# A change to a kernel

A Trainium2 kernel in Tile for eight cores. Each change is traced through the code before it is run; then its result is given, and at the end why.

## The inputs

From the reference program:

~~~python
kernel_name = 'mk_xattn_seq_d2_seqx_r8_c1c2a3'
~~~

The reference program's inputs, by name, type and shape, before any split over the cores:

~~~text
x: bfloat16 [128, 64, 160]
ctx_2048: bfloat16 [128, 64, 256]
L0_xattn_Wq: bfloat16 [160, 160]
L0_xattn_Wk: bfloat16 [160, 256]
L0_xattn_Wv: bfloat16 [160, 256]
L0_xattn_Wk_ip: bfloat16 [160, 256]
L0_xattn_Wv_ip: bfloat16 [160, 256]
L0_xattn_Wo: bfloat16 [160, 160]
L0_xattn_bo: bfloat16 [160]
L1_xattn_a1_wq: bfloat16 [160, 1280]
L1_xattn_a1_wk: bfloat16 [160, 1280]
L1_xattn_a1_wv: bfloat16 [160, 1280]
L1_xattn_a1_wo: bfloat16 [1280, 160]
L1_xattn_a1_bo: bfloat16 [160]
L1_xattn_a2_wq: bfloat16 [160, 1280]
L1_xattn_a2_wk: bfloat16 [256, 1280]
L1_xattn_a2_wv: bfloat16 [256, 1280]
L1_xattn_a2_wo: bfloat16 [1280, 160]
L1_xattn_a2_bo: bfloat16 [160]
L1_xattn_ff_w1: bfloat16 [160, 1280]
L1_xattn_ff_b1: bfloat16 [1280]
L1_xattn_ff_w2: bfloat16 [640, 160]
L1_xattn_ff_b2: bfloat16 [160]
L1_xattn_ln1_g: bfloat16 [160]
L1_xattn_ln1_b: bfloat16 [160]
L1_xattn_ln2_g: bfloat16 [160]
L1_xattn_ln2_b: bfloat16 [160]
L1_xattn_ln3_g: bfloat16 [160]
L1_xattn_ln3_b: bfloat16 [160]
~~~

## The kernel

This version passes the check below.

~~~python
import ml_dtypes
import numpy as np
from concourse import bass, mybir
BF = mybir.dt.bfloat16
F32 = mybir.dt.float32
I32 = mybir.dt.int32
AF = mybir.ActivationFunctionType
ALU = mybir.AluOpType
NT = 8
G = 2
TPG = NT // G
GT = TPG * 128
SHIFT = (30.0, 40.0, 50.0)
ZLO, ZHI = 1e-32, 1e35
TINY = 2.0**-126
NGOOD = 1024
VH = ((0, 8), (8, 16), (16, 20))
def input_shard_spec():
    return {
        "x": (("core_a", "core_b", "hbm"), None, None),
        "ctx_2048": (("core_a", "core_b", "hbm"), None, None),
    }
def kernel(tc, ins, outs):
    nc = tc.nc
    out = outs[0]
    W = {k.replace("L1_xattn_", ""): v for k, v in ins.items()}
    pools = [
        tc.tile_pool(name="const", bufs=1),
        tc.tile_pool(name="work", bufs=2),
        tc.tile_pool(name="small", bufs=4),
        tc.tile_pool(name="vp", bufs=3),
        tc.tile_pool(name="qk", bufs=5),
        tc.tile_pool(name="t2k", bufs=7),
        tc.tile_pool(name="psum", bufs=8, space=bass.MemoryType.PSUM),
    ]
    const, work, small, vp, qk, t2k, psum = [p.__enter__() for p in pools]
    load = {"act": 0.0, "dve": 0.0}
    def ps_f32():
        return psum.tile([128, 512], F32, tag="ps", name="ps")
    def ps_bf():
        return psum.tile([128, 1024], BF, tag="ps", name="ps")
    def ca(n):
        load["act"] += n * 0.833 + 60
    def cd(n, r=1.0):
        load["dve"] += n * 1.042 / r + 68
    def evac(o, i, n, bf=False):
        a = load["act"] + n * 0.833 + 60
        d = load["dve"] + n * 1.042 / (2 if bf else 1) + 68
        if a <= d:
            nc.scalar.copy(o, i)
            load["act"] = a
        else:
            nc.vector.tensor_copy(out=o, in_=i)
            load["dve"] = d
    ident_d = nc.inline_tensor(np.eye(128, dtype=ml_dtypes.bfloat16), name="ident_c")
    mk = np.zeros((128, 22), np.float32)
    for p in range(128):
        mk[p, (p % 32) // 8] = 1.0
        mk[p, 6 + p // 8] = 1.0
        for v in range(2):
            mk[p, 4 + v] = float((p % 32) // 8 == 2 * ((p // 32) % 2) + v)
    mask_d = nc.inline_tensor(mk, name="mask_c")
    nc.scalar.preload_act_table_set("natural_log_exp_and_others")
    ident = const.tile([128, 128], BF, name="ident")
    mask = const.tile([128, 22], F32, name="mask")
    xf = W["x"][:].rearrange("b s c -> (b s) c").rearrange("(p t) c -> t p c", t=128)
    cf = W["ctx_2048"][:].rearrange("b s c -> (b s) c").rearrange("(p t) c -> t p c", t=128)
    w0 = {}
    cin = [t2k.tile([128, TPG, 256], BF, name="cin", tag="t2k") for g in range(G)]
    xin = [const.tile([128, TPG, 160], BF, name=f"xin{g}") for g in range(G)]
    for nm, kk in (("Wk", 256), ("Wq", 160), ("Wv", 256), ("Wo", 160)):
        w0[nm] = work.tile([128, 2, 256], BF, name="raw" + nm, tag="gt", bufs=4)
    nc.sync.dma_start(out=ident[:], in_=ident_d[:])
    nc.sync.dma_start(out=cin[0][:], in_=cf[:, 0:TPG])
    for nm in ("Wk", "Wq", "Wv", "Wo"):
        nc.scalar.dma_start(out=w0[nm][0:80, :, 0 : W["L0_xattn_" + nm].shape[1]], in_=W["L0_xattn_" + nm][:].rearrange("(k p) c -> p k c", p=80))
    nc.sync.dma_start(out=xin[0][:], in_=xf[:, 0:TPG])
    nc.sync.dma_start(out=mask[:], in_=mask_d[:])
    nc.sync.dma_start(out=cin[1][:], in_=cf[:, TPG:NT])
    nc.sync.dma_start(out=xin[1][:], in_=xf[:, TPG:NT])
    vec = const.tile([16, 256], BF, name="vec")
    nc.vector.memset(vec[:].bitcast(F32), 0.0)
    def bcast_row(nm):
        t = const.tile([128, 160], BF, name="bc_" + nm)
        nc.gpsimd.dma_start(t[:], W[nm][:].unsqueeze(0).broadcast_to([128, 160]))
        return t
    b_o0 = bcast_row("L0_xattn_bo")
    def load_w160(nm, n):
        t = const.tile([128, n], BF, name="w_" + nm)
        nc.sync.dma_start(out=t[:], in_=W[nm][0:128, :])
        if nm == "a1_wv":
            u = const.tile([128, 512], BF, name="wt_" + nm)
            for r, (h0, h1) in enumerate(VH):
                nc.sync.dma_start(out=u[32 * r : 32 * r + 32, 0 : (h1 - h0) * 64], in_=W[nm][128:160, h0 * 64 : h1 * 64])
            return t, u
        u = const.tile([128, 3, 128], BF, name="wt_" + nm)
        for r in range(4):
            nc.sync.dma_start(out=u[32 * r : 32 * r + 32, 0 : (13 - r) // 4, :],
                              in_=W[nm][128:160, :].rearrange("p (c n) -> p c n", n=128)[:, r:10:4, :])
        return t, u
    def load_w256(nm, n):
        t = const.tile([128, 2, n], BF, name="w_" + nm)
        nc.sync.dma_start(out=t[:], in_=W[nm][:].rearrange("(k p) n -> p k n", p=128))
        return t
    def load_wo(nm):
        t = const.tile([128, 10, 160], BF, name="w_" + nm)
        nc.sync.dma_start(out=t[:], in_=W[nm][:].rearrange("(k p) n -> p k n", p=128))
        return t
    for i, nm in enumerate(("ln1_g", "ln1_b", "ln2_g", "ln2_b", "ln3_g", "ln3_b")):
        nc.gpsimd.dma_start(vec[i : i + 1, 0:160], W[nm][:].unsqueeze(0))
        nc.gpsimd.dma_start(
            vec[i : i + 1, 160:256].rearrange("o (r c) -> o r c", r=3),
            W[nm][128:160].unsqueeze(0).unsqueeze(0).broadcast_to([1, 3, 32]),
        )
    nc.gpsimd.dma_start(vec[6:16, 0:128], W["ff_b1"][:].rearrange("(r c) -> r c", r=10))
    wk2 = load_w256("a2_wk", 1280)
    wv2 = load_w256("a2_wv", 1280)
    wq1 = load_w160("a1_wq", 1280)
    wk1 = load_w160("a1_wk", 1280)
    wv1 = load_w160("a1_wv", 1280)
    b_a1 = bcast_row("a1_bo")
    b_a2 = bcast_row("a2_bo")
    b_f2 = bcast_row("ff_b2")
    wo1 = load_wo("a1_wo")
    wq2 = load_w160("a2_wq", 1280)
    wo2 = load_wo("a2_wo")
    wf1 = load_w160("ff_w1", 1280)
    wf2 = const.tile([128, 5, 160], BF, name="wf2")
    nc.sync.dma_start(out=wf2[:], in_=W["ff_w2"][:].rearrange("(k p) n -> p k n", p=128))
    v0blk = const.tile([128, NT * 2, 10, 18], BF, name="v0blk")
    nc.vector.memset(v0blk[:].bitcast(F32), 0.0)
    nc.vector.memset(v0blk[0:64, :, :, 8:9], 1.0)
    nc.vector.memset(v0blk[64:128, :, :, 17:18], 1.0)
    NPT = 6
    ptb = [const.tile([128, 8, 128], BF, name=f"ptb{i}") for i in range(NPT)]
    for t in ptb:
        nc.gpsimd.memset(t[:], TINY)
    ptn = [0]
    vcol = const.tile([128, 32], F32, name="vcol")
    def wT(nm, nk):
        t = const.tile([128, nk, 256], BF, name="T" + nm)
        raw = w0[nm]
        width = W["L0_xattn_" + nm].shape[1]
        ps = ps_bf()
        for k in range(nk):
            kw = min(128, width - 128 * k)
            for b in range(2):
                nc.tensor.transpose(ps[0:kw, k * 256 + 80 * b : k * 256 + 80 * b + 80], raw[0:80, b, 128 * k : 128 * k + kw], ident[0:80, 0:80])
        for k in range(nk):
            kw = min(128, width - 128 * k)
            if kw < 128:
                nc.vector.memset(t[:, k, :].bitcast(F32), 0.0)
            nc.vector.tensor_copy(out=t[0:kw, k, 0:160], in_=ps[0:kw, k * 256 : k * 256 + 160])
            nc.vector.tensor_copy(
                out=t[0:kw, k, 160:256].rearrange("p (r c) -> p r c", r=3),
                in_=ps[0:kw, k * 256 + 128 : k * 256 + 160].unsqueeze(1).broadcast_to([kw, 3, 32]),
            )
        return t
    xres = const.tile([128, NT, 160], F32, name="xres")
    good = const.tile([128, 6], F32, name="good")
    gtot = const.tile([128, 1], F32, name="gtot")
    gsum = const.tile([128, 2], BF, name="gsum")
    evf = const.tile([128, 8, 2], BF, name="evf")
    ones = const.tile([128, 1], F32, name="ones")
    nc.gpsimd.memset(ones[:], 1.0)
    rzall = const.tile([128, 3, NT, 20], F32, name="rzall")
    y = xin
    perm = const.tile([128, 2, 192], BF, name="perm")
    nc.gpsimd.memset(perm[:].bitcast(F32), 0.0)
    for sh in range(2):
        nc.gpsimd.tensor_copy(out=perm[:, sh, 64:128], in_=ident[:, sh:128:2])
    ctxT = [const.tile([128, 2, GT], BF, name=f"ctxT{g}") for g in range(G)]
    T0 = {}
    st = [dict() for _ in range(G)]
    def ln_a(g, li, bias, pr, newton=False):
        d = st[g]
        if pr == 0:
            d[("nh", li)] = t2k.tile([128, TPG, 256], BF, name="nh", tag="t2k")
            if li == 3:
                d["xb"] = t2k.tile([128, TPG, 256], BF, name="xb", tag="t2k")
        nh = d[("nh", li)]
        mv = small.tile([128, 2, 2], F32, name="mv")
        for k in range(2):
            sx = small.tile([128, 6], F32, name="st")
            nc.vector.bn_stats(out=sx[:], in_=xres[:, g * TPG + 2 * pr + k, :])
            nc.vector.bn_aggr(out=mv[:, k, :], in_=sx[:])
            cd(160)
            cd(10)
        rstd = small.tile([128, 2], F32, name="rstd")
        if newton:
            ve = small.tile([128, 2], F32, name="ve")
            ta = small.tile([128, 2], F32, name="ta")
            nc.vector.tensor_scalar(out=ve[:], in0=mv[:, :, 1], scalar1=1e-5, scalar2=None, op0=ALU.add)
            nc.vector.tensor_scalar(out=ta[:].bitcast(I32), in0=ve[:].bitcast(I32), scalar1=1, scalar2=None, op0=ALU.logical_shift_right)
            nc.vector.tensor_scalar(out=rstd[:].bitcast(I32), in0=ta[:].bitcast(I32), scalar1=-1, scalar2=0x5F3759DF, op0=ALU.mult, op1=ALU.add)
            for _ in range(3):
                nc.vector.tensor_tensor(out=ta[:], in0=rstd[:], in1=rstd[:], op=ALU.mult)
                nc.vector.scalar_tensor_tensor(out=ta[:], in0=ta[:], scalar=-0.5, in1=ve[:], op0=ALU.mult, op1=ALU.mult)
                nc.vector.scalar_tensor_tensor(out=rstd[:], in0=ta[:], scalar=1.5, in1=rstd[:], op0=ALU.add, op1=ALU.mult)
            cd(700)
        else:
            lnv = small.tile([128, 2], F32, name="lnv")
            nc.scalar.activation(lnv[:], mv[:, :, 1], AF.Ln, bias=1e-5)
            nc.scalar.activation(rstd[:], lnv[:], AF.Exp, scale=-0.5)
            ca(200)
        for k in range(2):
            i = 2 * pr + k
            xt = xres[:, g * TPG + i, :]
            kw = dict(scalar1=mv[:, k, 0:1], scalar2=rstd[:, k : k + 1], op0=ALU.subtract, op1=ALU.mult)
            nc.vector.tensor_scalar(out=nh[:, i, 0:128], in0=xt[:, 0:128], **kw)
            nc.vector.tensor_scalar(out=nh[:, i, 128:256].rearrange("p (r c) -> p r c", r=4),
                                    in0=xt[:, 128:160].unsqueeze(1).broadcast_to([128, 4, 32]), **kw)
            cd(250)
            cd(60)
        for k in range(2):
            p = g * TPG + 2 * pr + k
            nc.gpsimd.tensor_tensor(out=d["xb"][:, 2 * pr + k, 0:160] if li == 3 else xres[:, p, :], in0=xres[:, p, :], in1=bias[:], op=ALU.add)
    def ln_b(g, li, t0=0, t1=TPG):
        nh = st[g][("nh", li)]
        ps = [ps_bf(), ps_bf()]
        n = (t1 - t0) * 128
        for k in range(2):
            for i in range(t0, t1):
                o = (i - t0) * 128
                nc.tensor.transpose(ps[k][:, o : o + 128], nh[:, i, 128 * k : 128 * k + 128], ident[:])
        if t0 == 0:
            st[g]["nT"] = [work.tile([128, GT], BF, name=f"nT{k}", bufs=3) for k in range(2)]
        nT = st[g]["nT"]
        c = 2 * (li - 1)
        ts = slice(128 * t0, 128 * t1)
        nc.vector.tensor_scalar(out=nT[0][:, ts], in0=ps[0][:, 0:n], scalar1=vcol[:, c : c + 1], scalar2=vcol[:, c + 1 : c + 2],
                                op0=ALU.mult, op1=ALU.add)
        nc.scalar.activation(nT[1][:, ts], ps[1][:, 0:n], AF.Identity, scale=vcol[:, 16 + c : 17 + c], bias=vcol[:, 17 + c : 18 + c])
        cd(n, 2)
        ca(n + 200)
    def unit160(items):
        banks = [ps_f32() for _ in items]
        for b, (lhs, rhs, lt, rt, w) in enumerate(items):
            nc.tensor.matmul(banks[b][:, 0:w], lt, rt, start=True, stop=False)
        for b, (lhs, rhs, lt, rt, w) in enumerate(items):
            nc.tensor.matmul(banks[b][:, 0:w], lhs, rhs, start=False, stop=True)
        return banks
    def tail_item(g, wt, c, ts=slice(0, GT)):
        w, u = wt
        nT = st[g]["nT"]
        r = slice(32 * (c % 4), 32 * (c % 4) + 32)
        return (w[:, c * 128 : c * 128 + 128], nT[0][:, ts], u[r, c // 4, :], nT[1][r, ts], ts.stop - ts.start)
    def projT_unit(g, chunks):
        chunks = sorted(chunks, key=lambda z: z[2] % 4)
        banks = unit160([tail_item(g, wt, c) for _, wt, c in chunks])
        for (dst, _, c), ps in zip(chunks, banks):
            evac(dst[:, c, :], ps[:], 512)
    def projV_unit(g, V, wv, i):
        nT = st[g]["nT"]
        w, u = wv
        ts = slice(128 * i, 128 * i + 128)
        items = []
        for r, (h0, h1) in enumerate(VH):
            n = (h1 - h0) * 64
            rs = slice(32 * r, 32 * r + 32)
            items.append((nT[0][:, ts], w[:, h0 * 64 : h1 * 64], nT[1][rs, ts], u[rs, 0:n], n))
        for (h0, h1), ps in zip(VH, unit160(items)):
            evac_v(V, i, h0, h1, ps)
    def evac_v(V, i, h0, h1, ps):
        n = (h1 - h0) * 64
        evac(V[:, i, h0:h1, 0:64], ps[:, 0:n].rearrange("p (h d) -> p h d", d=64), n)
    def new_v():
        V = vp.tile([128, TPG, 20, 65], BF, name="V", tag="V")
        nc.gpsimd.memset(V[:, :, :, 64:65], 1.0)
        return V
    def new_qk():
        return qk.tile([128, 10, GT], BF, name="QK", tag="qk")
    def seg_qkv1(g):
        d = st[g]
        def first():
            d["Q"], d["K"], d["V"] = new_qk(), new_qk(), new_v()
        units = [[("Q", c) for c in range(0, 4)], [("K", c) for c in range(0, 4)], [("Q", c) for c in range(4, 8)],
                 [("K", c) for c in range(4, 8)], [("Q", 8), ("Q", 9), ("K", 8), ("K", 9)]]
        segs = []
        for u, cs in enumerate(units):
            def f(u=u, cs=cs):
                if u == 0:
                    first()
                if u == 4:
                    for n in ("Q", "K"):
                        projT_unit(g, [(d[n], wq1 if n == "Q" else wk1, c) for n2, c in cs if n2 == n])
                else:
                    projT_unit(g, [(d[n], wq1 if n == "Q" else wk1, c) for n, c in cs])
            segs.append(f)
        for i in range(TPG):
            segs.append(lambda i=i: projV_unit(g, d["V"], wv1, i))
        return segs
    def seg_q2(g):
        d = st[g]
        segs = []
        for cs in (range(0, 4), range(4, 8), range(8, 10)):
            def f(cs=cs):
                if cs[0] == 0:
                    d["Q2"] = new_qk()
                projT_unit(g, [(d["Q2"], wq2, c) for c in cs])
            segs.append(f)
        return segs
    def seg_kv2(g):
        d = st[g]
        segs = []
        for c in range(0, 10, 2):
            def f(c=c):
                if c == 0:
                    d["K2"], d["V2"] = new_qk(), new_v()
                for cc in (c, c + 1):
                    ps = ps_f32()
                    for k in range(2):
                        nc.tensor.matmul(ps[:], wk2[:, k, cc * 128 : cc * 128 + 128], ctxT[g][:, k, :], start=(k == 0), stop=(k == 1))
                    evac(d["K2"][:, cc, :], ps[:], 512)
            segs.append(f)
        for i in range(TPG):
            def f(i=i):
                for h0, h1 in VH:
                    ps = ps_f32()
                    n = (h1 - h0) * 64
                    for k in range(2):
                        nc.tensor.matmul(ps[:, 0:n], ctxT[g][:, k, 128 * i : 128 * i + 128], wv2[:, k, h0 * 64 : h1 * 64],
                                         start=(k == 0), stop=(k == 1))
                    evac_v(d["V2"], i, h0, h1, ps)
            segs.append(f)
        return segs
    def safe_softmax(scores, scale, v_of, dh, out_ap):
        H2 = [slice(0, 64), slice(64, 128)]
        for h4 in range(0, 20, 4):
            ps = ps_f32()
            for k in range(4):
                scores(ps[:, 128 * k : 128 * k + 128], h4 + k)
            v = ps[:].rearrange("p (h k) -> p h k", k=128)
            mx = small.tile([128, 4], F32, name="mx")
            sub = work.tile([128, 4, 64], F32, name="sub", tag="gt", bufs=4)
            P = work.tile([128, 4, 128], BF, name="P", tag="gt", bufs=4)
            nc.vector.memset(P[:].bitcast(F32), 0.0)
            for r in H2:
                nc.vector.tensor_reduce(out=mx[r, :], in_=v[r, :, r], axis=mybir.AxisListType.X, op=ALU.max)
                nc.vector.tensor_tensor(out=sub[r, :, :], in0=v[r, :, r], in1=mx[r, :].unsqueeze(2).broadcast_to([64, 4, 64]), op=ALU.subtract)
                nc.scalar.activation(P[r, :, r], sub[r, :, :], AF.Exp, scale=scale)
            pp = ps_bf()
            for k in range(4):
                nc.tensor.transpose(pp[:, 128 * k : 128 * k + 128], P[:, k, :], ident[:])
            PT = work.tile([128, 4, 128], BF, name="PTs", tag="gt", bufs=4)
            nc.vector.tensor_copy(out=PT[:].rearrange("p h q -> p (h q)"), in_=pp[:, 0:512])
            po = ps_f32()
            for k in range(4):
                nc.tensor.matmul(po[:, (dh + 1) * k : (dh + 1) * (k + 1)], PT[:, k, :], v_of(h4 + k), start=True, stop=True)
            pov = po[:, 0 : 4 * (dh + 1)].rearrange("p (h e) -> p h e", e=dh + 1)
            rz = small.tile([128, 4], F32, name="rzs")
            nc.vector.reciprocal(out=rz[:], in_=pov[:, :, dh])
            nc.vector.tensor_tensor(out=out_ap[:, h4 : h4 + 4, :], in0=pov[:, :, 0:dh], in1=rz[:].unsqueeze(2).broadcast_to([128, 4, dh]), op=ALU.mult)
    def safe_l0(g):
        d = st[g]
        p0 = g * TPG
        xr = t2k.tile([128, TPG, 256], BF, name="xr", tag="t2k")
        nc.sync.dma_start(out=xr[:, :, 0:160], in_=xf[:, p0 : p0 + TPG])
        for r in range(3):
            nc.vector.tensor_copy(out=xr[:, :, 160 + 32 * r : 192 + 32 * r], in_=xr[:, :, 128:160])
        nc.vector.tensor_tensor(out=xres[:, p0 : p0 + TPG, :], in0=xr[:, :, 0:160], in1=b_o0[:].unsqueeze(1).broadcast_to([128, TPG, 160]), op=ALU.add)
        ps = ps_bf()
        for k in range(2):
            for i in range(TPG):
                o = k * 512 + i * 128
                nc.tensor.transpose(ps[:, o : o + 128], xr[:, i, 128 * k : 128 * k + 128], ident[:])
        xT = t2k.tile([128, 2, GT], BF, name="xT", tag="t2k")
        nc.vector.tensor_copy(out=xT[:], in_=ps[:].rearrange("p (k t) -> p k t", k=2))
        qk0 = []
        for w, xin_t in ((T0["Wq"], xT), (T0["Wk"], ctxT[g])):
            dst = t2k.tile([128, 2, GT], BF, name="qk0", tag="t2k")
            for c in range(2):
                pq = ps_f32()
                for k in range(2):
                    nc.tensor.matmul(pq[:], w[:, k, c * 128 : c * 128 + 128], xin_t[:, k, :], start=(k == 0), stop=(k == 1))
                nc.vector.tensor_copy(out=dst[:, c, :], in_=pq[:])
            qk0.append(dst)
        q0, k0 = qk0
        d["on0"] = t2k.tile([128, TPG, 256], BF, name="on0", tag="t2k")
        nc.vector.memset(d["on0"][:, :, 160:256], 0.0)
        for i in range(TPG):
            cs = slice(128 * i, 128 * i + 128)
            pv0 = ps_f32()
            for k in range(2):
                nc.tensor.matmul(pv0[:, 0:160], ctxT[g][:, k, cs], T0["Wv"][:, k, 0:160], start=(k == 0), stop=(k == 1))
            V0 = small.tile([128, 20, 9], BF, name="V0s", bufs=2)
            nc.vector.memset(V0[:, :, 8:9], 1.0)
            nc.vector.tensor_copy(out=V0[:, :, 0:8], in_=pv0[:, 0:160].rearrange("p (h e) -> p h e", e=8))
            def scores(o, h, cs=cs):
                km = small.tile([128, 128], BF, name="kms", bufs=2)
                nc.vector.tensor_scalar(out=km[:], in0=k0[:, h // 16, cs], scalar1=mask[:, 6 + h % 16 : 7 + h % 16], scalar2=None, op0=ALU.mult)
                nc.tensor.matmul(o, q0[:, h // 16, cs], km[:], start=True, stop=True)
            safe_softmax(scores, float(1.0 / np.sqrt(8.0)), lambda h, V0=V0: V0[:, h, :], 8,
                         d["on0"][:, i, 0:160].rearrange("p (h e) -> p h e", e=8))
        for f in seg_l0(g)[-2:]:
            f()
    def safe_group(g):
        d = st[g]
        safe_l0(g)
        ln_b(g, 1)
        for f in seg_qkv1(g):
            f()
        for f in seg_attn(g, "Q", "K", "V", wo1, 2, b_a2, False, safe=True):
            f()
        ln_b(g, 2)
        for f in seg_kv2(g) + seg_q2(g):
            f()
        for f in seg_attn(g, "Q2", "K2", "V2", wo2, 3, b_f2, False, safe=True):
            f()
        ln_b(g, 3)
        yf = t2k.tile([128, TPG, 256], BF, name="yf", tag="t2k")
        d["yf"] = yf[:].rearrange("p a b -> p (a b)")[:, 0:640]
        for f in seg_ff(g, 0, TPG, d["yf"].rearrange("p (a b) -> p a b", b=160)):
            f()
    def seg_attn(g, Qn, Kn, Vn, wo, li, bias, by_dma, safe=False):
        d = st[g]
        pj = [(i, j) for i in range(TPG) for j in range(10)]
        loc = {}
        def S(u):
            ps = [ps_f32(), ps_f32()]
            pt = ptb[ptn[0] % NPT]
            ptn[0] += 1
            for s, (i, j) in enumerate(pj[4 * u : 4 * u + 4]):
                for hp in range(2):
                    r = slice(64 * hp, 64 * hp + 64)
                    nc.tensor.matmul(ps[hp][:, 128 * s : 128 * s + 128], d[Kn][r, j, 128 * i : 128 * i + 128],
                                     d[Qn][r, j, 128 * i : 128 * i + 128], start=True, stop=True)
                    loc[(i, 2 * j + hp)] = (pt, 4 * hp + s)
            for hp in range(2):
                v = ps[hp][:].rearrange("p (s q) -> p s q", q=128)
                for bp in range(2):
                    r = slice(64 * bp, 64 * bp + 64)
                    nc.scalar.activation(pt[r, 4 * hp : 4 * hp + 4, r], v[r, :, r], AF.Exp, bias=-SHIFT[li - 1], scale=0.125)
                    ca(256)
        def PV(i):
            on = work.tile([128, 20, 64], BF, name="On", tag="oo", bufs=6)
            d[("on", i)] = on
            for h0, h1 in ((0, 7), (7, 14), (14, 20)):
                n = h1 - h0
                po = ps_f32()
                for h in range(h0, h1):
                    pt, sl = loc[(i, h)]
                    nc.tensor.matmul(po[:, (h - h0) * 65 : (h - h0) * 65 + 65], pt[:, sl, :], d[Vn][:, i, h, :], start=True, stop=True)
                pov = po[:, 0 : n * 65].rearrange("p (j d) -> p j d", d=65)
                rz = rzall[:, li - 1, g * TPG + i, h0:h1]
                nc.vector.reciprocal(out=rz, in_=pov[:, :, 64])
                nc.vector.tensor_tensor(out=on[:, h0:h1, :], in0=pov[:, :, 0:64], in1=rz.unsqueeze(2).broadcast_to([128, n, 64]), op=ALU.mult)
                cd(n * 64)
                cd(40)
        def T(i):
            on = d[("on", i)]
            OT = work.tile([128, 10, 128], BF, name="OT", tag="oo", bufs=6)
            d[("OT", i)] = OT
            if by_dma:
                nc.sync.dma_start_transpose(out=OT[:], in_=on[:].rearrange("p h d -> p (h d)"))
                return
            for b in range(2):
                ps = ps_bf()
                for j in range(5):
                    nc.tensor.transpose(ps[:, j * 128 : j * 128 + 128], on[:, 2 * (5 * b + j) : 2 * (5 * b + j) + 2, :].rearrange("p j d -> p (j d)"), ident[:])
                evac(OT[:, 5 * b : 5 * b + 5, :], ps[:, 0:640].rearrange("p (j q) -> p j q", q=128), 640, True)
        def WO(i):
            p = g * TPG + i
            pw = ps_f32()
            for j in range(10):
                nc.tensor.matmul(pw[:, 0:160], d[("OT", i)][:, j, :], wo[:, j, :], start=(j == 0), stop=(j == 9))
            nc.vector.tensor_tensor(out=xres[:, p, :], in0=pw[:, 0:160], in1=xres[:, p, :], op=ALU.add)
            cd(160)
            if i % 2 == 1:
                ln_a(g, li, bias, i // 2, newton=(li == 3 and g == 1))
        def safe_PV(i):
            cs = slice(128 * i, 128 * i + 128)
            on = work.tile([128, 20, 64], BF, name="On", tag="oo", bufs=6)
            d[("on", i)] = on
            def scores(o, h):
                r = slice(64 * (h % 2), 64 * (h % 2) + 64)
                nc.tensor.matmul(o, d[Qn][r, h // 2, cs], d[Kn][r, h // 2, cs], start=True, stop=True)
            safe_softmax(scores, 0.125, lambda h: d[Vn][:, i, h, :], 64, on[:])
        if safe:
            return [f for i in range(TPG) for f in (lambda i=i: safe_PV(i), lambda i=i: T(i), lambda i=i: WO(i))]
        return [
            lambda: (S(0), S(1)), lambda: (S(2), S(3)), lambda: (PV(0), T(0) if by_dma else None),
            lambda: (S(4), S(5)), lambda: (PV(1), T(1) if by_dma else T(0)),
            lambda: (S(6), S(7)), lambda: (WO(0), PV(2), T(2) if by_dma else T(1)),
            lambda: (S(8), S(9)), lambda: (WO(1), PV(3), T(3) if by_dma else T(2)),
            lambda: (WO(2), None if by_dma else T(3)), lambda: WO(3),
        ]
    def seg_l0(g):
        d = st[g]
        p0 = g * TPG
        def a0():
            xr = t2k.tile([128, TPG, 256], BF, name="xr", tag="t2k")
            nc.vector.tensor_copy(out=xr[:, :, 0:160], in_=xin[g][:])
            for r in range(3):
                nc.vector.tensor_copy(out=xr[:, :, 160 + 32 * r : 192 + 32 * r], in_=xin[g][:, :, 128:160])
            for i in range(TPG):
                nc.gpsimd.tensor_tensor(out=xres[:, p0 + i, :], in0=xin[g][:, i, :], in1=b_o0[:], op=ALU.add)
            ps = ps_bf()
            for k in range(2):
                for i in range(TPG):
                    nc.tensor.transpose(ps[:, k * 512 + i * 128 : k * 512 + i * 128 + 128], cin[g][:, i, 128 * k : 128 * k + 128], ident[:])
            evac(ctxT[g][:], ps[:].rearrange("p (k t) -> p k t", k=2), 1024, True)
            ps = ps_bf()
            for k in range(2):
                for i in range(TPG):
                    nc.tensor.transpose(ps[:, k * 512 + i * 128 : k * 512 + i * 128 + 128], xr[:, i, 128 * k : 128 * k + 128], ident[:])
            xT = t2k.tile([128, 2, GT], BF, name="xT", tag="t2k")
            evac(xT[:], ps[:].rearrange("p (k t) -> p k t", k=2), 1024, True)
            d["xT"] = xT
        def kq(which):
            w, src = (T0["Wk"], ctxT[g]) if which == "k0" else (T0["Wq"], d["xT"])
            dst = t2k.tile([128, 2, GT], BF, name=which, tag="t2k")
            for c in range(2):
                ps = ps_f32()
                for k in range(2):
                    nc.tensor.matmul(ps[:], w[:, k, c * 128 : c * 128 + 128], src[:, k, :], start=(k == 0), stop=(k == 1))
                evac(dst[:, c, :], ps[:], 512)
            d[which] = dst
            if which == "k0":
                km = work.tile([128, 2 * TPG, 4, 64], BF, name="km", tag="km", bufs=2)
                km1 = work.tile([128, TPG, 2, 64], BF, name="km1", bufs=2)
                for v in range(4):
                    nc.vector.tensor_scalar(out=km[:, :, v, :], in0=dst[:, 0, :].rearrange("p (b k) -> p b k", k=64),
                                            scalar1=mask[:, v : v + 1], scalar2=None, op0=ALU.mult)
                    cd(200)
                for bp in range(2):
                    r = slice(64 * bp, 64 * bp + 64)
                    for v in range(2):
                        nc.vector.tensor_scalar(out=km1[r, :, v, :], in0=dst[r, 1, :].rearrange("p (i b k) -> p i b k", b=2, k=64)[:, :, bp, :],
                                                scalar1=mask[r, 4 + v : 5 + v], scalar2=None, op0=ALU.mult)
                        cd(100)
                d["km"], d["km1"] = km, km1
        def v0():
            for bb in range(2):
                ps = ps_f32()
                for b4 in range(4):
                    b = 4 * bb + b4
                    for hp in range(2):
                        for k in range(2):
                            nc.tensor.matmul(ps[64 * hp : 64 * hp + 64, b4 * 80 : b4 * 80 + 80],
                                             ctxT[g][:, k, b * 64 : b * 64 + 64],
                                             T0["Wv"][:, k, 0:160].rearrange("p (j h d) -> p h j d", h=2, d=8)[:, hp],
                                             start=(k == 0), stop=(k == 1))
                for hp in range(2):
                    evac(v0blk[64 * hp : 64 * hp + 64, g * 2 * TPG + 4 * bb : g * 2 * TPG + 4 * bb + 4, :, 9 * hp : 9 * hp + 8].rearrange("p b j d -> p (b j) d"),
                         ps[64 * hp : 64 * hp + 64, 0:320].rearrange("p (bj d) -> p bj d", d=8), 320)
        def s0(i, half):
            km, km1, q0 = d["km"], d["km1"], d["q0"]
            pts = d.setdefault(("pts", i), {})
            ps = [ps_f32(), ps_f32()]
            if half == 0:
                d[("pt", i)] = work.tile([128, 2, 2, 320], BF, name="pt", tag="oo", bufs=6)
            pt = d[("pt", i)][:, half]
            for s in range(5):
                for bk in range(2):
                    rg = 2 * half + bk
                    r = slice(32 * rg, 32 * rg + 32)
                    if s < 4:
                        bp, v = s // 2, s % 2
                        jj, c = 2 * rg + v, 0
                        lt = km[r, 2 * i + bp, 2 * v : 2 * v + 2, :]
                    else:
                        bp, jj, c = half, 8 + bk, 1
                        lt = km1[r, i, :, :]
                    t0 = i * 128 + bp * 64
                    nc.tensor.matmul(ps[bk][:, s * 64 : s * 64 + 64], lt.rearrange("p v k -> p (v k)"), q0[r, c, t0 : t0 + 64], start=True, stop=True)
                    pts[(bp, jj)] = pt[:, bk, s * 64 : s * 64 + 64]
            for bk in range(2):
                nc.scalar.activation(pt[:, bk, :], ps[bk][:, 0:320], AF.Exp, bias=-SHIFT[0], scale=float(1.0 / np.sqrt(8.0)))
                ca(320)
        def pv0(i0):
            if i0 == 0:
                d["on0"] = t2k.tile([128, TPG, 256], BF, name="on0", tag="t2k")
                nc.gpsimd.memset(d["on0"][:, :, 160:256], 0.0)
            for i in (i0, i0 + 1):
                po = ps_f32()
                for (bp, jj), sl in sorted(d[("pts", i)].items(), key=lambda z: (z[0][1], z[0][0])):
                    nc.tensor.matmul(po[64 * bp : 64 * bp + 64, jj * 18 : jj * 18 + 18],
                                     sl, v0blk[:, 2 * (p0 + i) + bp, jj, :], start=True, stop=True)
                pov = po[:, 0:180].rearrange("p (h d) -> p h d", d=9)
                rz = rzall[:, 0, p0 + i, :]
                nc.vector.tensor_scalar(out=rz, in0=pov[:, :, 8], scalar1=TINY, scalar2=None, op0=ALU.max)
                nc.vector.reciprocal(out=rz, in_=rz)
                cd(120)
                nc.vector.tensor_tensor(out=d["on0"][:, i, 0:160].rearrange("p (h d) -> p h d", d=8), in0=pov[:, :, 0:8],
                                        in1=rz.unsqueeze(2).broadcast_to([128, 20, 8]), op=ALU.mult)
                cd(160)
        def t0():
            on = d["on0"]
            ps = ps_bf()
            for k in range(2):
                for i in range(TPG):
                    nc.tensor.transpose(ps[:, k * 512 + i * 128 : k * 512 + i * 128 + 128], on[:, i, 128 * k : 128 * k + 128], ident[:])
            oT = t2k.tile([128, 2, GT], BF, name="oT", tag="t2k")
            evac(oT[:], ps[:].rearrange("p (k t) -> p k t", k=2), 1024, True)
            d["oT"] = oT
        def wo0():
            for pr in range(2):
                pw = ps_f32()
                for i in range(2):
                    t = 2 * pr + i
                    for k in range(2):
                        nc.tensor.matmul(pw[:, i * 160 : i * 160 + 160], d["oT"][:, k, t * 128 : t * 128 + 128],
                                         T0["Wo"][:, k, 0:160], start=(k == 0), stop=(k == 1))
                nc.vector.tensor_tensor(out=xres[:, p0 + 2 * pr : p0 + 2 * pr + 2, :], in0=pw[:, 0:320].rearrange("p (i c) -> p i c", c=160),
                                        in1=xres[:, p0 + 2 * pr : p0 + 2 * pr + 2, :], op=ALU.add)
                cd(320)
            for pr in range(2):
                ln_a(g, 1, b_a1, pr)
        segs = [a0, lambda: kq("k0"), lambda: kq("q0"), v0]
        for i in range(TPG):
            for half in range(2):
                segs.append(lambda i=i, half=half: s0(i, half))
                if i == 2 and half == 0:
                    segs.append(lambda: pv0(0))
        segs += [lambda: pv0(2), t0, wo0]
        return segs
    def seg_ff(g, t0, t1, dst=None):
        d = st[g]
        ts = slice(128 * t0, 128 * t1)
        n = 128 * (t1 - t0)
        def f1(cs):
            order = sorted([(c + 5, 0) for c in cs] + [(c, 1) for c in cs], key=lambda z: z[0] % 4)
            banks = dict(zip(order, unit160([tail_item(g, wf1, c, ts) for c, _ in order])))
            for c in cs:
                gt = work.tile([128, GT], BF, name="gt", bufs=4)
                nc.scalar.activation(gt[:, 0:n], banks[(c + 5, 0)][:, 0:n], AF.Gelu, bias=vcol[:, 11 + c : 12 + c])
                ca(n + 140)
                nc.vector.scalar_tensor_tensor(out=d["aT"][:, c, ts], in0=banks[(c, 1)][:, 0:n], scalar=vcol[:, 6 + c : 7 + c], in1=gt[:, 0:n],
                                               op0=ALU.add, op1=ALU.mult)
                cd(n + 60)
        def f2(pr):
            pw = ps_f32()
            p = g * TPG + 2 * pr
            for sh in range(2):
                o = pw[:, sh * 160 : sh * 160 + 160]
                for t in range(2):
                    nc.tensor.matmul(o, perm[:, sh, 64 - 64 * t : 192 - 64 * t], d["xb"][:, 2 * pr + t, 0:160], start=(t == 0), stop=False)
                for c in range(5):
                    nc.tensor.matmul(o, d["aT"][:, c, 256 * pr + sh : 256 * pr + 256 : 2], wf2[:, c, :], start=False, stop=(c == 4))
            evac((y[g] if dst is None else dst)[:, 2 * pr : 2 * pr + 2, :], pw[:, 0:320].rearrange("p (i c) -> p i c", c=160), 320)
            if dst is None:
                send(g, pr)
        def first():
            if t0 == 0:
                d["aT"] = work.tile([128, 5, GT], BF, name="aT", tag="km", bufs=2)
            f1((0, 2))
        return [first, lambda: f1((1, 3)), lambda: f1((4,))] + [lambda pr=pr: f2(pr) for pr in range(t0 // 2, t1 // 2)]
    def mix(a, b):
        out = []
        run([lambda f=f: out.append(f) for f in a], [lambda f=f: out.append(f) for f in b])
        return out
    def check_part(a, t0, t1, slot):
        v = rzall[:, a, t0:t1, :]
        mm = small.tile([128, 2], F32, name="mm")
        nc.vector.tensor_reduce(out=mm[:, 0:1], in_=v, axis=mybir.AxisListType.XY, op=ALU.max)
        nc.vector.tensor_reduce(out=mm[:, 1:2], in_=v, axis=mybir.AxisListType.XY, op=ALU.min)
        hi = small.tile([128, 1], F32, name="hi")
        nc.vector.tensor_scalar(out=hi[:], in0=mm[:, 0:1], scalar1=1.0 / ZLO, scalar2=None, op0=ALU.is_lt)
        nc.vector.scalar_tensor_tensor(out=good[:, slot : slot + 1], in0=mm[:, 1:2], scalar=1.0 / ZHI, in1=hi[:], op0=ALU.is_gt, op1=ALU.mult)
        cd(400)
    def run(a, b=()):
        a, b = list(a), list(b)
        n, m = len(a), len(b)
        ib = 0
        for k, f in enumerate(a):
            f()
            while ib < m and (ib + 1) * n <= (k + 1) * m:
                b[ib]()
                ib += 1
        for f in b[ib:]:
            f()
    of = out[:].rearrange("b s c -> (b s) c").rearrange("(r q p s) c -> p q r (s c)", r=8, q=4, s=2)
    cc = None
    ev = {}
    def send(g, pr):
        k = 2 * g + pr
        cc.remote_dma_broadcast_einops(ev[k][:], y[g][:, 2 * pr : 2 * pr + 2, :].rearrange("p a b -> p (a b)"), remote_sem=cc.sems[k],
                                       repeat="R p f -> S p R f")
    def store(k):
        cc.wait_inc(cc.sems[k], 16, acquire=[ev[k][:]])
        for h in range(2):
            nc.sync.dma_start(out=of[:, k, 4 * h : 4 * h + 4], in_=ev[k][:, 4 * h : 4 * h + 4])
    with tc.manual_schedule(engines={mybir.EngineType.PE}):
        for nm in ("Wk", "Wq", "Wv", "Wo"):
            T0[nm] = wT(nm, 2)
        la, lb = seg_l0(0), seg_l0(1)
        k2a, k2b = seg_kv2(0), seg_kv2(1)
        qa, qb = seg_qkv1(0), seg_qkv1(1)
        run(la[0:4])
        run(la[4:], mix(lb[0:7], k2a[0:5]))
        pv = ps_bf()
        nc.tensor.transpose(pv[:, 0:16], vec[:, 0:128], ident[0:16, 0:16])
        nc.tensor.transpose(pv[:, 16:32], vec[:, 128:256], ident[0:16, 0:16])
        nc.vector.tensor_copy(out=vcol[:], in_=pv[:, 0:32])
        run(lb[7:10], k2a[5:9])
        ln_b(0, 1)
        run(lb[10:], qa[0:5])
        a1a, a1b = [seg_attn(g, "Q", "K", "V", wo1, 2, b_a2, True) for g in range(G)]
        run(qa[5:])
        run(a1a[0:2])
        ln_b(1, 1)
        run(a1a[2:9], qb)
        run([a1b[0], a1b[1], a1a[9], a1b[2], a1b[3], a1a[10]], k2b[0:2])
        run(a1b[4:9], [k2b[2], lambda: ln_b(0, 2)] + seg_q2(0))
        a2a, a2b = [seg_attn(g, "Q2", "K2", "V2", wo2, 3, b_f2, g == 0) for g in range(G)]
        run([a2a[0], a2a[1], k2b[3], a1b[9], a2a[2], a2a[3], a1b[10]], k2b[4:6])
        run(a2a[4:9], k2b[6:9] + [lambda: ln_b(1, 2)])
        et = [qk.tile([128, 2, 8, 320], BF, name="ev", tag="qk") for g in range(G)]
        for k in range(4):
            ev[k] = et[k // 2][:, k % 2]
        with tc.collective(replica_groups=[list(range(8))], shared_outs=[e[:] for e in et] + [evf[:]], sems=5) as cc:
            fa, fb0, fb1 = seg_ff(0, 0, 4), seg_ff(1, 0, 2), seg_ff(1, 2, 4)
            with tc.manual_schedule(engines={mybir.EngineType.PE, mybir.EngineType.Activation}):
                q2b = seg_q2(1)
                run([q2b[0], q2b[1], a2a[9], a2b[0], q2b[2], a2b[1], a2a[10], a2b[2], a2b[3], a2b[4], a2b[5]])
                ln_b(0, 3)
                run([a2b[7], a2b[6], fa[0], a2b[8]])
                run(fa[1:])
                store(0)
                store(1)
                ln_b(1, 3, 0, 2)
                for slot, (a, t0, t1) in enumerate(((0, 0, NT), (1, 0, TPG), (1, TPG, NT), (2, 0, 2), (2, 2, TPG))):
                    check_part(a, t0, t1, slot)
                run([a2b[9], fb0[0], a2b[10]])
                run(fb0[1:])
                check_part(2, TPG, NT, 5)
                nc.vector.tensor_reduce(out=gtot[:], in_=good[:], axis=mybir.AxisListType.X, op=ALU.min)
                nc.vector.tensor_copy(out=gsum[:], in_=gtot[:].broadcast_to([128, 2]))
                cc.remote_dma_broadcast_einops(evf[:], gsum[:], remote_sem=cc.sems[4], repeat="R p f -> S p R f")
                ln_b(1, 3, 2, 4)
                store(2)
                run(fb1)
                store(3)
                cc.wait_inc(cc.sems[4], 16, acquire=[evf[:]])
                ge = const.tile([128, 1], F32, name="ge")
                nc.vector.tensor_reduce(out=ge[:], in_=evf[:, :, 0], axis=mybir.AxisListType.X, op=ALU.add)
                pg = ps_f32()
                nc.tensor.matmul(pg[0:1, 0:1], ge[:], ones[:], start=True, stop=True)
                gi = const.tile([1, 1], I32, name="gi")
                nc.vector.tensor_copy(out=gi[:], in_=pg[0:1, 0:1])
    ok = nc.values_load(gi[0:1, 0:1], min_val=0, max_val=1024)
    with tc.If(ok < NGOOD):
        for g in range(G):
            safe_group(g)
        ef = [qk.tile([128, 8, 640], BF, name="evs", tag="qk") for g in range(G)]
        with tc.collective(replica_groups=[list(range(8))], shared_outs=[e[:] for e in ef], sems=G) as cc:
            for g in range(G):
                cc.remote_dma_broadcast_einops(ef[g][:], st[g]["yf"], remote_sem=cc.sems[g], repeat="R p f -> S p R f")
            for g in range(G):
                cc.wait_inc(cc.sems[g], 16, acquire=[ef[g][:]])
        for g in range(G):
            for pr in range(2):
                nc.sync.dma_start(out=of[:, 2 * g + pr], in_=ef[g][:, :, 320 * pr : 320 * pr + 320])
    for p in reversed(pools):
        p.__exit__(None, None, None)
~~~

## The check

Each version is built for the chip and then run in the instruction-level simulator with its race detector on. The run must end, and the outputs must be finite and agree with the reference within bounds. A version can fail by a data race, a semaphore race, a deadlock, NaN or inf, wrong values, a read of memory that it has not written, or a refusal by the build. The simulator fills memory that was never written with NaN and refuses most reads of bytes that still belong to an earlier tile. Tile gives a tile its slot at its first write; tiles of one tag take their slots in the order in which the code first writes them, while other ready work may be reordered; a deadlock over slots is found when the kernel is built.

## Change 1, to the kernel above

~~~diff
--- before.py
+++ after.py
@@ -10,7 +10,7 @@
 G = 2
 TPG = NT // G
 GT = TPG * 128
-SHIFT = (30.0, 40.0, 50.0)
+SHIFT = (130.0, 40.0, 50.0)
 ZLO, ZHI = 1e-32, 1e35
 TINY = 2.0**-126
 NGOOD = 1024
~~~

### Trace

1. The only hunk sets `SHIFT = (130.0, 40.0, 50.0)`. It touches `SHIFT[0]`, read only in `s0`: `AF.Exp, bias=-SHIFT[0], scale=float(1.0 / np.sqrt(8.0))`. `seg_attn` is called with li 2 and 3, so it reads `SHIFT[1]` and `SHIFT[2]`. No tile, tag, bank, semaphore or shape changes.

2. Values in `s0`: the probability is exp(s - 130). For s near 0 this is about 3.5e-57, below any fp32 number, so `pt` becomes 0. A normal fp32 value needs s above about 43. The score data are not printed; ordinary scores sit far below that. Before, exp(-30) was about 1e-13.

3. Does a zero sum give inf or 0*inf? `pv0` multiplies zeros by `v0blk`, so `pov[:, :, 8]` is 0. Next comes `scalar1=TINY, scalar2=None, op0=ALU.max`, giving 2^-126, and the reciprocal is 2^126, about 8.5e37, which is finite. `on0` is 0 * 8.5e37 = 0. Closed by the max with TINY.

4. The fast path then runs with a layer-0 attention of zero. `xres` is x plus bias, finite. In the later layers `ptb` holds `TINY` in its off-diagonal blocks, so a fully underflowed row still has a positive sum in column 64. Shifts 40 and 50 still guard overflow. No NaN source appears; the fast result `y` is finite but wrong.

5. Is the wrong result noticed? `check_part(0, 0, NT)` takes the max of `rzall[:, 0]`: 8.5e37. `scalar1=1.0 / ZLO, ... op0=ALU.is_lt` tests 8.5e37 < 1e32, giving 0. So `good[:, 0]` is 0 and the min over six slots gives `gtot` = 0. A sum anywhere in layer 0 below 1e-32 clears its partition. A row that survives has Z above 1e-32 and is accurate, since its shift cancels in the division.

6. All cores broadcast `gsum`; `ge` sums eight flags and the matmul with `ones` sums partitions. `gi` is 0, or at least under 1024 if any partition fails. `tc.If(ok < NGOOD)` is taken. Every core sums the same eight contributions, so all take the same branch, and the collective inside has all its peers.

7. Is the fallback itself right? `safe_l0` reloads x by DMA from `xf`, which matters because `y = xin` was overwritten. It fills columns 160:256 of `xr`, so all 256 columns exist before the transposes. `xres` is rewritten in full with `b_o0`. `ctxT`, `T0`, `mask`, `vcol` and `perm` are const tiles, still live.

8. Head masks: h = 0 uses mask column 6, partitions 0..7, chunk 0; h = 15 uses column 21, partitions 120..127; h = 19 uses chunk 1, column 9, partitions 24..31, the first copy of the tail. Correct. `Wv` gives natural columns 0:160; `V0` gets its ones in column 8.

9. `safe_softmax`: each bank gets four 128-column score blocks, all 512 columns written. `mx`, `sub` and the exp cover both halves; `P` is zeroed first, so the cross blocks are 0. The exponent uses s - max, so every sum is at least 1 before rounding and the reciprocal is finite. `po` uses 36 columns for dh = 8 and 260 for dh = 64, within 512. The output is [q, e] as needed. `SHIFT` is not used here.

10. `seg_l0(g)[-2:]` is `t0, wo0`; `on0` columns 160:256 are memset. `ln_a` supplies `nh` for `ln_b(g, 1)`. `safe_PV`, `T`, `WO` follow per tile, with `T` on PE because by_dma is False. For li 3 `xb` is written before `seg_ff` reads it.

11. Output: `yf` 640 columns are filled by two `f2` calls of 320, broadcast into `ef`, waited for at 16, and stored to `of[:, 2 * g + pr]`. That is the same index k = 2g + pr as `store`, so it overwrites the wrong values. Does the earlier store race? Both are DMAs on the same DRAM tensor, whose dependencies are tracked and waited for. The Trainium skill's DMA page says only a full completion semaphore orders two DMAs; the tracked dependency supplies that wait.

12. Slots inside the branch: the build already schedules these tiles in both versions, so nothing there changes with a float.

13. Weighing: the fast path is discarded by the `is_lt` test, and the fallback recomputes from inputs with a max-subtracted softmax. The riskiest access is the fallback's collective into the `qk` slots at run time, closed by `shared_outs` and `wait_inc(..., 16, acquire=...)`. The forecast is a slower run with right values.

Verdict before the run: it passes the check (chance of passing: 82 in 100).

### Result

The version failed with a data race.

~~~text
concourse.bass_interp.WorkerRaceCondition: Worker process crashed during simulation: 1 (exit code 1), 2 (exit code 1), 3 (exit code 1), 4 (exit code 1), 5 (exit code 1), 6 (exit code 1), 7 (exit code 1), 8 (exit code 1)
Worker 1 raised bass_rust.PsumBankConflict: PSUM bank conflict (core 0): PE WRITE(ps_4427) and the earlier PE WRITE(ps_4427) both use PSUM bank 3, partitions 0-31, and nothing orders them: the earlier instruction is PE instruction #4191 and engine PE is only synchronized with PE instructions through #4165. PSUM collision: two Tensor Engine matmuls from different row tiles (stationary operands at SBUF partitions 0 and 64, tiling mode 64x128) write the same PSUM bank quadrant (partitions 0-127 and 0-127) without ordering. The PE array runs different row tiles of one tiling mode concurrently; on  [cut]
Prior Instruction I-4428 :  PE Matmult wait:S[Activation_88]>=393 out=[dt.float32@ps_4427_set:[[512, 128], [1, 128]]] in=[dt.bfloat16@QK_4295_set:[[5120, 64], [1, 128]], dt.bfloat16@QK_4294_set:[[5120, 64], [1, 128]]] start_tensor_calc=True stop_tensor_calc=True tile_size=(64, 128) tile_position=(0, 0) ldweights=False  layer=timed_kernel
Current Instruction I-4429 :  PE Matmult out=[dt.float32@ps_4427_set+128:[[512, 128], [1, 128]]] in=[dt.bfloat16@QK_4295_set+327680:[[5120, 64], [1, 128]], dt.bfloat16@QK_4294_set+327680:[[5120, 64], [1, 128]]] start_tensor_calc=True stop_tensor_calc=True tile_size=(64, 128) tile_position=(64, 0) ldweights=False  layer=timed_kernel
Prior Instruction Traceback:
File "kernel.py", line 745, in kernel
safe_group(g)
File "kernel.py", line 404, in safe_group
f()
File "kernel.py", line 480, in <lambda>
return [f for i in range(TPG) for f in (lambda i=i: safe_PV(i), lambda i=i: T(i), lambda i=i: WO(i))]
~~~

## Trying a fix

The message, cut after "concurrently; on", names I-4428 and I-4429: two PE writes to `ps_4427`, bank 3, at columns 0 and 128. Their stationary operands start at partitions 0 and 64 (offset 327680 = 64 * 5120). The printed traceback, the prior instruction's, leads through `safe_PV`. There `r` follows `h % 2`, while `safe_softmax` puts four heads in one bank, so heads 0 and 1 use different row tiles. PE is synchronized only through #4165, before #4191; queue order does not separate row tiles. `SHIFT[0] = 130.0` set it off by making `ok < NGOOD` true. A repair needs one row tile per bank. Zero-padding K to 128 rows does that inside `scores`, as layer 0 does with masks, leaving the shared softmax alone. `S` and `s0` already separate row tiles by bank.

~~~diff
--- before.py
+++ after.py
@@ -475,5 +475,8 @@
             def scores(o, h):
                 r = slice(64 * (h % 2), 64 * (h % 2) + 64)
-                nc.tensor.matmul(o, d[Qn][r, h // 2, cs], d[Kn][r, h // 2, cs], start=True, stop=True)
+                km = small.tile([128, 128], BF, name="kms", bufs=2)
+                nc.vector.memset(km[:], 0.0)
+                nc.vector.tensor_copy(out=km[r, :], in_=d[Kn][r, h // 2, cs])
+                nc.tensor.matmul(o, d[Qn][:, h // 2, cs], km[:], start=True, stop=True)
             safe_softmax(scores, 0.125, lambda h: d[Vn][:, i, h, :], 64, on[:])
         if safe:
~~~

Every score matmul now spans all 128 rows, so one bank sees no second row tile; the other head's rows meet zeros and add nothing. The tile reuses the two `kms` slots of the same shape, so no SBUF is added. Full writes precede each read. The remaining risk is a second fault later in the fallback, perhaps in its collective or final stores, which the first failure stopped short of. Chance of passing: 77 in 100.

The patched version passed the check.

The run confirms that the race is gone and that nothing after it in the branch fails; the patched version was not run on a chip. The patch cures the fault, giving up the overlap of 64-row tiles and adding a memset and a copy per head. "leads through `safe_PV`": the printed frames end at a line that also lists `T` and `WO`; the `QK` operands single it out. "Every score matmul" means the fallback's; `S` keeps 64 rows. "A repair needs one row tile per bank" is stricter than the rule: a wait that orders the two row tiles would also answer the message.

## Why change 1 failed

The deciding rule is in the message and in the Trainium skill's PSUM page: different row tiles may not write one bank at the same time, and software must order them.

The fault is not only the simulator's: for a chip, the PSUM page reports error 1004 for such writes at 4 or more columns, and these write 128 (this kernel on a chip: not run).

In the kernel above, the untaken branch kept these lines from executing.

The trace in hindsight. Step 9 went wrong. It checked columns, zeroing and the exponent of `safe_softmax`, noted that each bank gets "four 128-column score blocks", and never asked which partitions the operands start at. It thereby passed matmuls to disjoint columns of one bank as safe, though `S`, with `ps[hp]`, shows the safe layout.

Step 10 passed `safe_PV` in half a sentence. Step 13 therefore named the fallback's collective as the riskiest access, which the message does not blame.

Steps 2 to 6, that the branch is taken, hold. Step 11 leaned on a "tracked dependency" between the two stores without quoting a line that shows it, and the failing run stopped before those stores could be judged. The patched version keeps `SHIFT[0] = 130.0`, so it takes the same branch, and it passed. That bears out what steps 11 and 13 conclude about the stores and the collective; the forecast of step 13 was false.

To carry over. When a constant makes a formerly untaken branch run, check that branch as new code. For each PSUM bank that several matmuls write, list the operands' start partitions and row counts, since different row tiles of one tiling mode must not write the same bank quadrant unordered. `unit160` writes a bank from 32 rows and then from 128, which are two tiling modes, and passes.
